# A change to a kernel

A Trainium2 kernel in Tile for eight cores. Each change is traced through the code before it is run; then its result is given, and at the end why.

## The inputs

From the reference program:

~~~python
kernel_name = 'mk_adj_resnorm_d2_adj_128_bdc0b7'
~~~

The reference program's inputs, by name, type and shape, before any split over the cores:

~~~text
x: bfloat16 [32, 512, 128]
adj: bfloat16 [512, 512]
L0_gnn_weight_1: bfloat16 [128, 128, 7]
L1_gnn_w3_w: bfloat16 [128, 256]
L1_gnn_w3_b: bfloat16 [128]
L1_gnn_u3_w: bfloat16 [128, 128]
L1_gnn_u3_b: bfloat16 [128]
L1_gnn_w4_w: bfloat16 [128, 256]
L1_gnn_w4_b: bfloat16 [128]
L1_gnn_w5_w: bfloat16 [128, 256]
L1_gnn_w5_b: bfloat16 [128]
L1_gnn_u5_w: bfloat16 [128, 128]
L1_gnn_u5_b: bfloat16 [128]
~~~

## The kernel

This version passes the check below.

~~~python
import concourse.bass as bass
import concourse.tile as tile
from concourse import mybir
from concourse.masks import make_identity
ACT = mybir.ActivationFunctionType
ALU = mybir.AluOpType
BF = mybir.dt.bfloat16
F32 = mybir.dt.float32
NB = 4
T = 4
def input_shard_spec():
    return {"x": (("core_a", "core_b", "hbm"), None, None)}
def kernel(tc, ins, outs):
    nc = tc.nc
    x, adj, w = ins["x"], ins["adj"], ins["L0_gnn_weight_1"]
    out = outs[0]
    with (
        tc.sbuf_pool(name="const", bufs=1) as cp,
        tc.sbuf_pool(name="work", bufs=1) as wp,
        tc.psum_pool(name="ps", bufs=1) as pp,
    ):
        adj_sb = cp.tile([128, T, 512], BF, name="adj_sb")
        nc.sync.dma_start(out=adj_sb[:], in_=adj[:, :].rearrange("(p t) j -> p t j", t=T))
        x_sb = cp.tile([128, NB, T, 128], BF, name="x_sb")
        for b in range(NB):
            nc.scalar.dma_start(out=x_sb[:, b], in_=x[b].rearrange("(p t) c -> p t c", t=T))
        w_sb = cp.tile([128, 128, 7], BF, name="w_sb")
        nc.sync.dma_start(out=w_sb[:], in_=w[:, :, :])
        w3 = cp.tile([128, 256], BF, name="w3")
        w4 = cp.tile([128, 256], BF, name="w4")
        w5 = cp.tile([128, 256], BF, name="w5")
        u3 = cp.tile([128, 128], BF, name="u3")
        u5 = cp.tile([128, 128], BF, name="u5")
        for t_, nm in ((w3, "w3_w"), (w4, "w4_w"), (w5, "w5_w"), (u3, "u3_w"), (u5, "u5_w")):
            nc.gpsimd.dma_start(out=t_[:], in_=ins["L1_gnn_" + nm][:, :])
        brow = cp.tile([1, 5, 128], BF, name="brow")
        for i, nm in enumerate(("w3_b", "w4_b", "w5_b", "u3_b", "u5_b")):
            nc.gpsimd.dma_start(out=brow[:, i], in_=ins["L1_gnn_" + nm][:].rearrange("(a c) -> a c", a=1))
        ident = cp.tile([128, 128], BF, name="ident")
        make_identity(nc, ident[:])
        nident = cp.tile([128, 128], BF, name="nident")
        nc.vector.tensor_scalar(nident[:], ident[:], -1.0, None, ALU.mult)
        cmat = cp.tile([128, 128], BF, name="cmat")
        nc.vector.tensor_scalar(cmat[:], ident[:], 1.0 / 128, None, ALU.subtract)
        one = cp.tile([1, 1], BF, name="one")
        nc.vector.memset(one[:], 1.0)
        mhalf = cp.tile([128, T], F32, name="mhalf")
        nc.vector.memset(mhalf[:], -0.5)
        at = cp.tile([128, T, T, 128], BF, name="at")
        for s in range(T):
            ps = pp.tile([128, T, 128], BF, name=f"at_ps{s}", tag="ta", bufs=2)
            for t in range(T):
                nc.tensor.transpose(ps[:, t], adj_sb[:, t, s::T], ident[:])
            if s % 2:
                nc.scalar.copy(at[:, s], ps[:])
            else:
                nc.vector.tensor_copy(at[:, s], ps[:])
        xt = cp.tile([128, NB, T, 128], BF, name="xt")
        for b in range(NB):
            ps = pp.tile([128, T, 128], BF, name=f"xt_ps{b}", tag="ta", bufs=2)
            for t in range(T):
                nc.tensor.transpose(ps[:, t], x_sb[:, b, t], ident[:])
            if b % 2:
                nc.scalar.copy(xt[:, b], ps[:])
            else:
                nc.vector.tensor_copy(xt[:, b], ps[:])
        wm = cp.tile([128, 4, 128], F32, name="wm")
        nc.gpsimd.tensor_copy(wm[:, 0], w_sb[:, :, 0])
        nc.gpsimd.tensor_tensor(
            wm[:, 1:4],
            w_sb[:, :, 1:4].rearrange("p o k -> p k o"),
            w_sb[:, :, 4:7].rearrange("p o k -> p k o"),
            ALU.add,
        )
        wsum = cp.tile([128, 4], F32, name="wsum")
        nc.vector.tensor_reduce(wsum[:], wm[:], mybir.AxisListType.X, ALU.add)
        wmean = cp.tile([128, 4], F32, name="wmean")
        nc.vector.tensor_scalar(wmean[:], wsum[:], 1.0 / 128, None, ALU.mult)
        wc = cp.tile([128, 4, 128], BF, name="wc")
        for k in range(4):
            nc.vector.tensor_scalar(wc[:, k], wm[:, k], wmean[:, k : k + 1], None, ALU.subtract)
        wps = pp.tile([128, 4, 128], F32, name="wps", tag="m", bufs=2)
        def wmm(o, terms):
            for i, (l, r) in enumerate(terms):
                nc.tensor.matmul(o, lhsT=l, rhs=r, start=(i == 0), stop=(i == len(terms) - 1))
        def halves(t_, i_):
            return [(t_[:, 0:128], i_[:]), (t_[:, 128:256], i_[:])]
        wmm(wps[:, 0], halves(w4, ident))
        wmm(wps[:, 1], halves(w3, ident) + halves(w4, nident))
        wmm(wps[:, 2], halves(w5, ident))
        wmm(wps[:, 3], [(u3[:], ident[:])])
        lw = cp.tile([128, 5, 128], BF, name="lw")
        nc.vector.tensor_copy(lw[:, 0:4], wps[:])
        ups = pp.tile([128, 136], F32, name="ups", tag="m", bufs=2)
        wmm(ups[:, 0:128], [(u5[:], ident[:])])
        for i, (a, c) in enumerate(((1, 3), (0, 3), (2, 4))):
            wmm(ups[:, 128 + i : 129 + i], [(brow[:, a], one[:]), (brow[:, c], one[:])])
        nc.vector.tensor_copy(lw[:, 4], ups[:, 0:128])
        bias = cp.tile([128, 3], F32, name="bias")
        nc.vector.tensor_copy(bias[:], ups[:, 128:131])
        def stage(k, prev):
            s_new = wp.tile([128, T, NB, 128], BF, name=f"s{k}")
            for t in range(T):
                ps = pp.tile([128, NB, 128], F32, name=f"s{k}_ps{t}", tag="m", bufs=2)
                first = True
                if prev is not None:
                    for s in range(T):
                        nc.tensor.matmul(ps[:], lhsT=at[:, s, t], rhs=prev[:, s], start=first, stop=False, skip_group_check=True)
                        first = False
                for b in range(NB):
                    nc.tensor.matmul(ps[:, b], lhsT=xt[:, b, t], rhs=wc[:, k], start=first, stop=(b == NB - 1), skip_group_check=True)
                    first = False
                if t % 2:
                    nc.scalar.copy(s_new[:, t], ps[:])
                else:
                    nc.vector.tensor_copy(s_new[:, t], ps[:])
            return s_new
        s3 = stage(3, None)
        s2 = stage(2, s3)
        s1 = stage(1, s2)
        def norm(ps, dst, nm):
            ss = wp.tile([128, T], F32, name=f"ss{nm}", tag="ss", bufs=4)
            rs = wp.tile([128, T], F32, name=f"rs{nm}", tag="rs", bufs=4)
            for t in range(T):
                junk = wp.tile([128, 128], BF, name=f"junk{nm}_{t}", tag="junk", bufs=4)
                nc.scalar.activation(junk[:], ps[:, t], ACT.Square, scale=128.0**-0.5, accum_out=ss[:, t : t + 1])
            nc.gpsimd.tensor_scalar(ss[:], ss[:], 1e-5, None, ALU.add)
            nc.gpsimd.tensor_tensor(rs[:], ss[:], mhalf[:], ALU.pow)
            for t in range(T):
                if t % 2:
                    nc.scalar.activation(dst[:, t], ps[:, t], ACT.Copy, scale=rs[:, t : t + 1])
                else:
                    nc.vector.tensor_scalar(dst[:, t], ps[:, t], rs[:, t : t + 1], None, ALU.mult)
        def to_feature(src, nm, tag="ta"):
            ps = pp.tile([128, T, 128], BF, name=f"tp{nm}", tag=tag, bufs=2)
            for t in range(T):
                nc.tensor.transpose(ps[:, t], src[:, t], ident[:])
            return ps
        hn, ht, x2t = [], [], []
        for b in range(NB):
            ps = pp.tile([128, T, 128], F32, name=f"y{b}", tag="m", bufs=2)
            for t in range(T):
                for s in range(T):
                    nc.tensor.matmul(ps[:, t], lhsT=at[:, s, t], rhs=s1[:, s, b], start=(s == 0), stop=False, skip_group_check=True)
                nc.tensor.matmul(ps[:, t], lhsT=xt[:, b, t], rhs=wc[:, 0], start=False, stop=False, skip_group_check=True)
                nc.tensor.matmul(ps[:, t], lhsT=xt[:, b, t], rhs=cmat[:], start=False, stop=True, skip_group_check=True)
            h = wp.tile([128, T, 128], BF, name=f"hn{b}_0", tag=f"hn{b}", bufs=2)
            norm(ps, h, f"a{b}")
            tp = to_feature(h, f"x{b}")
            hT = cp.tile([128, T * 128], BF, name=f"x2t{b}")
            nc.vector.tensor_copy(hT[:], tp[:].rearrange("p t c -> p (t c)"))
            hn.append(h)
            ht.append(hT)
            x2t.append(hT)
        W4, D34, W5, U3, U5 = (lw[:, i] for i in range(5))
        every = cp.tile([128, 8, NB, T * 128], BF, name="every")
        mine = [cp.tile([128, T, 128], BF, name=f"mine{b}") for b in range(NB)]
        for step in range(5):
            for b in range(NB):
                nm = f"{step}_{b}"
                hT = ht[b]
                mps = pp.tile([128, 512], F32, name=f"m{nm}", tag="m", bufs=2)
                for s in range(T):
                    nc.tensor.matmul(mps[:], lhsT=hn[b][:, s], rhs=at[:, s].rearrange("q t p -> q (t p)"), start=(s == 0), stop=(s == T - 1))
                m = wp.tile([128, 512], BF, name=f"ms{nm}", tag="ms", bufs=4)
                nc.scalar.copy(m[:], mps[:])
                rz = pp.tile([128, 512], F32, name=f"rz{nm}", tag="rz", bufs=2)
                nc.tensor.matmul(rz[:], lhsT=U3, rhs=hT[:], start=True, stop=False, skip_group_check=True)
                nc.tensor.matmul(rz[:], lhsT=W4, rhs=m[:], start=False, stop=True, skip_group_check=True)
                r = wp.tile([128, 512], BF, name=f"r{nm}", tag="r", bufs=4)
                nc.scalar.activation(r[:], rz[:], ACT.Sigmoid, bias=bias[:, 0:1])
                nc.tensor.matmul(rz[:], lhsT=D34, rhs=m[:], start=False, stop=True, skip_group_check=True)
                z = wp.tile([128, 512], BF, name=f"z{nm}", tag="z", bufs=4)
                nc.scalar.activation(z[:], rz[:], ACT.Sigmoid, bias=bias[:, 1:2])
                rh = wp.tile([128, 512], BF, name=f"rh{nm}", tag="rh", bufs=4)
                nc.vector.tensor_tensor(rh[:], r[:], hT[:], ALU.mult)
                hv = pp.tile([128, 512], F32, name=f"hv{nm}", tag="hv", bufs=2)
                nc.tensor.matmul(hv[:], lhsT=W5, rhs=m[:], start=True, stop=False)
                nc.tensor.matmul(hv[:], lhsT=U5, rhs=rh[:], start=False, stop=True)
                g = wp.tile([128, 512], BF, name=f"g{nm}", tag="g", bufs=4)
                nc.scalar.activation(g[:], hv[:], ACT.Tanh, bias=bias[:, 2:3])
                d = wp.tile([128, 512], BF, name=f"d{nm}", tag="d", bufs=4)
                nc.vector.tensor_tensor(d[:], g[:], hT[:], ALU.subtract)
                e = wp.tile([128, 512], BF, name=f"e{nm}", tag="e", bufs=4)
                nc.vector.tensor_tensor(e[:], d[:], z[:], ALU.mult)
                if step < 4:
                    hT2 = wp.tile([128, 512], BF, name=f"ht{nm}", tag=f"ht{b}", bufs=2)
                    nc.vector.tensor_tensor(hT2[:], hT[:], e[:], ALU.add)
                    tp = to_feature(hT2[:].rearrange("p (t c) -> p t c", t=T), f"h{nm}")
                    h2 = wp.tile([128, T, 128], BF, name=f"hn{nm}", tag=f"hn{b}", bufs=2)
                    nc.vector.tensor_copy(h2[:], tp[:])
                    ht[b], hn[b] = hT2, h2
                else:
                    ps = pp.tile([128, T, 128], F32, name=f"f{b}", tag="m", bufs=2)
                    for t in range(T):
                        sl = slice(t * 128, (t + 1) * 128)
                        for i, src in enumerate((x2t[b], hT, e)):
                            nc.tensor.matmul(ps[:, t], lhsT=src[:, sl], rhs=cmat[:], start=(i == 0), stop=(i == 2), skip_group_check=True)
                    norm(ps, mine[b], f"f{b}")
        o_view = out[:, :, :].rearrange("(r b) (p t) c -> p r b (t c)", b=NB, t=T)
        for b in range(NB):
            with tc.collective(replica_groups=[list(range(8))], shared_outs=[every[:, :, b]], sems=1, stream=b) as cc:
                (recv,) = cc.sems
                n = cc.remote_dma_broadcast_einops(every[:, :, b], mine[b][:].rearrange("p t c -> p (t c)"), remote_sem=recv, repeat="R p f -> S p R f")
                cc.wait_inc(recv, n, acquire=[every[:, :, b]])
            nc.sync.dma_start(out=o_view[:, :, b], in_=every[:, :, b])
~~~

## The check

Each version is built for the chip and then run in the instruction-level simulator with its race detector on. The run must end, and the outputs must be finite and agree with the reference within bounds. A version can fail by a data race, a semaphore race, a deadlock, NaN or inf, wrong values, a read of memory that it has not written, or a refusal by the build. The simulator fills memory that was never written with NaN and refuses most reads of bytes that still belong to an earlier tile. Tile gives a tile its slot at its first write; tiles of one tag take their slots in the order in which the code first writes them, while other ready work may be reordered; a deadlock over slots is found when the kernel is built.

## Change 1, to the kernel above

~~~diff
--- before.py
+++ after.py
@@ -1,6 +1,7 @@
 import concourse.bass as bass
 import concourse.tile as tile
 from concourse import mybir
+from concourse.libnrt import PhysicalAddress, get_dma_mask_from_physical, logical_to_physical_core_id
 from concourse.masks import make_identity
 ACT = mybir.ActivationFunctionType
 ALU = mybir.AluOpType
@@ -198,9 +199,22 @@
                             nc.tensor.matmul(ps[:, t], lhsT=src[:, sl], rhs=cmat[:], start=(i == 0), stop=(i == 2), skip_group_check=True)
                     norm(ps, mine[b], f"f{b}")
         o_view = out[:, :, :].rearrange("(r b) (p t) c -> p r b (t c)", b=NB, t=T)
+        own = out[0:NB].rearrange("b (p t) c -> p b (t c)", t=T)
         for b in range(NB):
             with tc.collective(replica_groups=[list(range(8))], shared_outs=[every[:, :, b]], sems=1, stream=b) as cc:
                 (recv,) = cc.sems
-                n = cc.remote_dma_broadcast_einops(every[:, :, b], mine[b][:].rearrange("p t c -> p (t c)"), remote_sem=recv, repeat="R p f -> S p R f")
-                cc.wait_inc(recv, n, acquire=[every[:, :, b]])
-            nc.sync.dma_start(out=o_view[:, :, b], in_=every[:, :, b])
+                for arm in tc.SwitchCoreId([mybir.EngineType.Pool, mybir.EngineType.SP], n=128):
+                    rank = arm.logical % 8
+                    root = PhysicalAddress.from_phys(logical_to_physical_core_id(arm.logical - rank, arm.node_id_4), arm.node_id_4)
+                    if rank:
+                        cc.remote_dma(every[:, rank, b], mine[b][:].rearrange("p t c -> p (t c)"), remote_sem=recv, pid=root.pnc, routing_id=root.rid,
+                                      dma_engine_mask=get_dma_mask_from_physical(arm.pa.phys, root.phys))
+                    else:
+                        cc.wait_entry_barrier(synchronizes=[every[:, :, b]])
+                        n = 0
+                        for r in range(1, 8):
+                            peer = PhysicalAddress.from_phys(logical_to_physical_core_id(arm.logical + r, arm.node_id_4), arm.node_id_4)
+                            n += get_dma_mask_from_physical(peer.phys, arm.pa.phys).bit_count()
+                        cc.wait_inc(recv, n, acquire=[every[:, :, b]])
+                        nc.sync.dma_start(out=own[:, b], in_=mine[b][:].rearrange("p t c -> p (t c)"))
+                        nc.sync.dma_start(out=o_view[:, 1:8, b], in_=every[:, 1:8, b])
~~~

### Trace

1. The diff, hunk by hunk.
 - Import hunk: three names from `concourse.libnrt`. No buffer is touched.
 - `own = out[0:NB].rearrange("b (p t) c -> p b (t c)", t=T)`: a second view of the DRAM output, batches 0 to 3.
 - The broadcast and its unconditional `wait_inc` go. They are replaced by a `SwitchCoreId` over 128 arms on Pool and SP, and each arm is either a sender (`rank` nonzero) or the root (`rank` 0).
 - Sender arm: `cc.remote_dma` from `mine[b]` into `every[:, rank, b]` of the root, raising `recv`.
 - Root arm: entry barrier, a count `n`, `wait_inc(recv, n)`, then two SP stores, `own[:, b]` and `o_view[:, 1:8, b]`.
 - The old store of `every[:, :, b]`, which ran on every core, goes.
 - No tile, pool tag, PSUM bank or compute instruction changes.

2. Views and shapes. `out` is viewed as `"(r b) (p t) c -> p r b (t c)"` with b=4 and t=4. With eight ranks there are 32 batches of 512 rows by 128 columns. `own[:, b]` is partition p, batch b, 512 contiguous elements (t stride 128, c stride 1, so `(t c)` merges). `mine[b]` is `[128, T, 128]` BF, and its rearrangement is `[128, 512]`. Shapes match.
 - For b=0, `own` covers batch 0. `o_view[:, 1:8, 0]` covers batches 4, 8, ..., 28.
 - For b=3, `own` covers batch 3, and the other store covers batches 7, 11, ..., 31.
 - Do the two root stores overlap? `own` is r=0 and the other is r=1 to 7, so they are disjoint. Over the four trips they cover batches 0 to 31 once each.

3. Slots of `every`. The tile is `[128, 8, NB, T * 128]`. The destination `every[:, rank, b]` is `[128, 512]`, one slot per rank.
 - Rank 1 writes `every[:, 1, b]`, rank 4 writes `every[:, 4, b]`, rank 7 writes `every[:, 7, b]`.
 - `every[:, 0, b]` now has no writer. Is it read? The only remaining read is `in_=every[:, 1:8, b]`, which starts at slot 1. Slot 0 of the output comes from `mine[b]` through `own`. No unwritten byte is read.
 - Does the `acquire=[every[:, :, b]]` naming slot 0 matter? It declares the range handed over and moves no data on the printed line.

4. Who writes `mine[b]` before the remote read? `norm(ps, mine[b], f"f{b}")` at `step` 4 fills it: t=0 and 2 by Vector, t=1 and 3 by Scalar. That runs before the collective in program order, and `mine[b]` is a tracked tile read by both arms, so those four writes order before the reads. No later instruction writes `mine[b]`, so no write can overtake a remote DMA still reading it. Closed by `mine = [cp.tile(...) for b in range(NB)]`: four tiles, one generation each.

5. Semaphore count. The sender gives `dma_engine_mask=get_dma_mask_from_physical(arm.pa.phys, root.phys)`, that is (sender, root). The root adds `get_dma_mask_from_physical(peer.phys, arm.pa.phys).bit_count()` for r = 1 to 7, again (sender, root).
 - Is the argument order the same on both sides? Yes, in both the sender comes first.
 - Is the same peer named? For arm 0, peers are logical 1 to 7. Arm 5 has rank 5 and its root is logical 5 − 5 = 0. For arm 13, rank is 5 and root is 8; root arm 8 counts peers 9 to 15. The last group is root 120 with peers 121 to 127, within `n=128`.
 - Does one increment arrive per engine in the mask? The Trainium skill's DMA page says that each participating engine's last descriptor is a strongly ordered +1, and that only the full count means all the data landed. A sum of mask bits over seven senders is that full count if the remote form posts one per masked engine. The lines inside `remote_dma` are left out. The explicit mask on one side and its bit count on the other agree with that form.
 - Could a partial set of senders meet the wait? All seven contributions are required to reach the sum, since each sender contributes its own share once per collective. The count is therefore a full join.

6. Can `recv` be met by increments of another trip? Each b opens its own `tc.collective(... sems=1, stream=b)`, so `recv` is requested per trip. On senders no remote DMA raises `recv`, since only the root is a target, and their arms hold no `wait_inc` on it. The removed `wait_inc` on senders went with the removed data, because nothing on a sender reads `every` now. Closed.

7. May a sender write into the root before the root is ready? `shared_outs=[every[:, :, b]]` still declares the region, and the collective's entry protocol still covers all eight cores. `every` has no earlier reader or writer on any core, so no old value is at risk. The root additionally runs `cc.wait_entry_barrier(synchronizes=[every[:, :, b]])`. Could the barrier form a cycle with the senders? It precedes the root's `wait_inc`, and no sender waits for anything the root issues after that wait. The trips run in the same b order on all cores. No cycle shows in the printed lines.

8. Neighbours on the queues. Pool runs the remote send, SP the root's two stores, and both are named in the `SwitchCoreId` engine list. The SP stores follow `wait_inc`, which acquires the bytes that the second store reads. The first store reads only `mine[b]`, ordered in step 4. The two stores write disjoint DRAM, so the absence of completion order between them does no harm. No DMA transpose is in this kernel, so the hang of crossbar transposes beside remote writes does not apply.

9. Operand rules. Remote source and destination are both SBUF with 128 partitions in dim 0 and 512 contiguous BF elements, 1024 bytes per partition. Destination dim 0 steps one row. In `every[:, 1:8, b]` the r step is 4·512 elements inside the row of 8·4·512, so it does not run past the row. No cast and no accumulate is asked of SP.

10. Output coverage per core. Before, every core stored all 32 batches in its own `out`. Now only rank 0 stores anything, and cores 1 to 7 leave theirs unwritten. Is an unwritten `out` on those cores examined? If it is, NaN would be found there, since unwritten memory holds NaN. The line that selects which core's output is compared is left out; only `input_shard_spec` is printed, with no split for the output. Rank 0 holds the complete unsharded result. This stays open and is the main risk.

11. Weighing. Indices, counts, ordering and operand forms close. The riskiest new access is the root's read of `every[:, 1:8, b]`, closed by `cc.wait_inc(recv, n, acquire=[every[:, :, b]])` with the matching masks of step 5. The one certain change of meaning is that seven cores produce no output. With an unsharded output complete on the root, the forecast is a pass, with NaN on the other cores' outputs as the leading alternative.

Verdict before the run: it passes the check (chance of passing: 61 in 100).

### Result

The version passed the check.

## Why change 1 passed

A near version read memory that it had not written, or went out of bounds:

~~~text
concourse.bass_interp.WorkerFailure: Worker process crashed during simulation: 2 (exit code 1), 7 (exit code 1)
Worker 2 raised RuntimeError: Attempt to read data for sbuf tensor every_529 (id: 63) accessed memory that's uninitialized
(The other workers' errors are in this exception's `raised`, and on stderr.)
~~~

From that version to this one:

~~~diff
--- before.py
+++ after.py
@@ -204,5 +204,5 @@
             with tc.collective(replica_groups=[list(range(8))], shared_outs=[every[:, :, b]], sems=1, stream=b) as cc:
                 (recv,) = cc.sems
-                for arm in tc.SwitchCoreId([mybir.EngineType.Pool], n=128):
+                for arm in tc.SwitchCoreId([mybir.EngineType.Pool, mybir.EngineType.SP], n=128):
                     rank = arm.logical % 8
                     root = PhysicalAddress.from_phys(logical_to_physical_core_id(arm.logical - rank, arm.node_id_4), arm.node_id_4)
@@ -217,4 +217,4 @@
                             n += get_dma_mask_from_physical(peer.phys, arm.pa.phys).bit_count()
                         cc.wait_inc(recv, n, acquire=[every[:, :, b]])
-            nc.sync.dma_start(out=o_view[:, 1:8, b], in_=every[:, 1:8, b])
-            nc.sync.dma_start(out=own[:, b], in_=mine[b][:].rearrange("p t c -> p (t c)"))
+                        nc.sync.dma_start(out=own[:, b], in_=mine[b][:].rearrange("p t c -> p (t c)"))
+                        nc.sync.dma_start(out=o_view[:, 1:8, b], in_=every[:, 1:8, b])
~~~

The easiest place to break was the pair of output stores. Only the root's slots 1 to 7 of `every` are filled: each sender pushes `every[:, rank, b]` to `root` alone, so on the seven other cores nobody writes `every`. The version holds because the `nc.sync.dma_start` that reads `every[:, 1:8, b]` stands inside the `else` arm, after `cc.wait_inc(recv, n, acquire=[every[:, :, b]])`, and SP is in the switch's engine list. `wait_inc` by itself holds no engine; it makes the root's later read of `every[:, 1:8, b]` wait for `n`, the bits of the seven senders' masks. Slot 0 is never read; `mine[b]` goes out through `own`.

In the near version the switch covered Pool alone and both stores followed the loop, so every core read `every[:, 1:8, b]`. Workers 2 and 7 crashed, and worker 2's error names tensor `every_529` as read while uninitialized. The store into `o_view` is the only read of `every` (the other reads `mine[b]`), so the tie is firm for worker 2; worker 7's text is not shown, likely the same. Deciding rule, from the message and the check: a core's `nc.sync.dma_start` may read from its SBUF only bytes written on that core. The pass also shows that the senders' lack of any output store did not fail the check.

On a chip. No chip run of this version is shown, and a pass in the simulator leaves that open.

The trace in hindsight. The forecast was right. Step 3, with step 10's remark that only rank 0 stores, decided it, though step 3 checked slot 0 and did not say outright that the sender cores' `every` stays unwritten and unread; step 6 did ("nothing on a sender reads `every` now"). Step 10 rested on an unprinted line, which core's output is compared; the pass settles that doubt for this check. Step 5 rested on the left-out body of `remote_dma`; the pass supports the mask count in the simulator only. Step 7 leaned on the collective's unprinted entry protocol.

To carry over. When a broadcast becomes a gather to one core, check that every read of the receive buffer moves into the receiving core's arm, with its engine in the switch list, since the other cores never get those bytes.
